# A change to a kernel

A Trainium2 kernel in raw Bass. Each change is traced through the code before it is run; then its result is given, and at the end why.

## The kernel

This version passes the check below. Parts that the changes do not touch are left out, as marked.

~~~python
import numpy as np
import concourse.bass as bass
from concourse import mybir
from contextlib import ExitStack
F32 = mybir.dt.float32
F32R = mybir.dt.float32r
BF16 = mybir.dt.bfloat16
U32 = mybir.dt.uint32
I32 = mybir.dt.int32
ACT = mybir.ActivationFunctionType
ALU = mybir.AluOpType
AX = mybir.AxisListType.X
P = 128
B, S, E = 4, 256, 256
KT = E // P
TPB = S // P
NT = B * TPB
# ... lines 18 to 39 left out
PAIRS = H1 // 2
# ... lines 41 to 77 left out
def build(nc, d, xs, ys, out):
    with ExitStack() as ctx:
# ... lines 80 to 92 left out
            def cut(self, *shape, dt=F32):
                n = int(np.prod(shape))
                words = -(-n // 2) if dt == BF16 else n
                assert self.at + words <= self.words, (self.at, words, self.words)
                v = arena[:, self.base + self.at:self.base + self.at + words]
                self.at += words
                if dt != F32:
                    v = v.bitcast(dt)
                names = " ".join("abcd"[:len(shape)])
                if len(shape) == 1:
                    return v
                return v.rearrange(f"p ({names}) -> p {names}", **dict(zip("abcd", shape)))
        PS = [ctx.enter_context(nc.psum_tensor(f"bank{i}", [P, 512], F32)) for i in range(8)]
# ... lines 106 to 142 left out
        arena = sb("arena", [P, N2 + N1 + N3])
        U2, U1, U3 = Region(0, N2), Region(N2, N1), Region(N2 + N1, N3)
# ... lines 145 to 157 left out
        w_vo = U1.cut(PAIRS, E)
# ... lines 159 to 162 left out
        U1.start(KT * H1 * P + PAIRS * E)
        w_qh = U1.cut(KT, H1, P)
        U1.start(w_qr_at)
        dx = [U1.cut(2, KT, S), U1.cut(2, KT, S)]
        w_f32 = U2.cut(3, 2 * FF)
        U2.start(0)
        w_oh = U2.cut(H1, E)
        qT = U3.cut(2, KT, S)
        kmask = U3.cut(2, KT, 8, S)
        sm = U3.cut(4, 4, P)
        PT = U3.cut(4, 4, P)
        U3.start(0)
        pair = lambda *shape: [U3.cut(*shape), U3.cut(*shape)]
        xq = pair(KT, S)
        xk = pair(KT, S)
        xv = pair(TPB, E)
        prob = U3.cut(KEYS + 1)[:, 0:KEYS]
        probT = pair(CB + TPB, P)
        ek_at = U3.at
        kf_lo = U3.cut(3, 2 * E)
        kf_at = U3.at
        kf_hi = U3.cut(2, 2 * E)
        xo = U3.cut(E)
        xoT = U3.cut(KT, P)
        fr = U3.cut(E)
        fq = U3.cut(NT, E, dt=BF16)
        U3.start(ek_at)
        m1 = U3.cut(KT, E + 2)
        U3.start(kf_at)
        m1T = U3.cut(KT, E)
        U3.start(2560)
        fqT = U3.cut(2, KT, S, dt=BF16)
        sg = U3.cut(2, 512)
        hh = U3.cut(2, FF)
        hr = U3.cut(FF)
        hq = U3.cut(2, FF, dt=BF16)
        hqT = U3.cut(2, FF // P, P, dt=BF16)
        U3.start(0)
        cT = U3.cut(S)
        cR = U3.cut(2, TPB, LAT)
        kg = U3.cut(2, KV1, S)
# ... lines 204 to 210 stand in the diff
        qf = late.cut(2, KT, S)
        eat = late.cut(2, KT, S)
        eav = late.cut(2, TPB, E)
        late.start(9984 - (NE * EXP_W - N2 - N1))
        gate = late.cut(B, KT, S)
        router_at = late.at
        late.start(0)
        xg = late.cut(2, E)
        xgT = late.cut(2, KT, P)
        sa = late.cut(FI)
        hs = late.cut(FI)
        hT = late.cut(FM, P)
        yt = late.cut(2, E)
        late.start(router_at)
        rt = late.cut(NT, NE)
        rt2 = late.cut(NT, NE)
        wgt = late.cut(NT, NE)
        slots = late.cut(NT, NE)
        rtop = late.cut(NT)
        rsm = late.cut(NT)
        rsi = late.cut(NT)
        shi = late.cut(NT)
        ssm = late.cut(NT)
        w_lo, w_hi = late.cut(NT), late.cut(NT)
        rcmp = late.cut(TPB, NE, NE)
        rcm2 = late.cut(TPB, NE, NE)
        kept16 = late.cut(NT, NE, dt=BF16)
        before16 = late.cut(P, dt=BF16)
        ones16 = late.cut(P, dt=BF16)
        tok_rows = late.cut(2, NT, dt=U32)
        out_rows = late.cut(2, NT, dt=U32)
        chosen = late.cut(NT, NE)
        etiles = late.cut(NE)
        eends = late.cut(NE)
        eskip = late.cut(NE)
        tcmp = late.cut(TILES, NE)
        tab = late.cut(2, TILES)
        table = late.cut(2, TILES, dt=I32)
# ... lines 249 to 261 left out
        names = """ld_const ld_x ld_xrow ld_attn0 ld_x0 ld_x1 ld_ctxT ld_ctxR ld_ffn ld_lat ld_cbias ld_wq ld_wo ld_out
            const_set ln_var ln_rstd ln_done xT_raw xT_done
# ... lines 264 to 270 left out
            d_t d_t_sb d_o d_o_sb d_y
# ... lines 272 to 276 left out
        G = {n: sem(n) for n in names}
# ... lines 278 to 294 left out
        def _(sp):
            def load(dst, src, s):
                sp.dma_start(dst, src).then_inc(G[s], 16)
# ... lines 298 to 304 left out
                load(w_x0[:, n, :, :], d[f"w_x0_{n}"], "ld_x0")
            def load_ctxT(b):
                load(ctxT[LO], d["ctxT"][b], "ld_ctxT")
            def load_ctxR(b):
                src = d["ctx"][b]
                load(ctxR[LO][:, 0:CB - 1, 0:E], src[0:(CB - 1) * P, :].rearrange("(t p) e -> p t e", p=P), "ld_ctxR")
                load(ctxR[LO][0:CLAST, CB - 1, 0:E], src[(CB - 1) * P:CTX, :], "ld_ctxR")
            load_ctxT(0)
            load_ctxR(0)
            for n in range(5):
                load(w_x1[:, n, :, :], d[f"w_x1_{n}"], "ld_x1")
            load(bg[:, :], d["bg"], "ld_x1")
            for n in range(3):
                load(w_f32[:, n, :], d[f"w_f{n}"], "ld_ffn")
            sp.wait_ge(G["const_set"], 6)
            xs_tiles = xs.rearrange("(t p) e -> p t e", p=P)
            for at in range(0, ROWS // P, NT):
                n = min(NT, ROWS // P - at)
                load(xs_tiles[:, at:at + n, :], zeros.unsqueeze(1).broadcast_to([P, n, E]), "ld_zero")
            load(w_kvc[:, :, :], d["w_kvc"], "ld_lat")
            load(w_ki[:, :, 0:LAT], d["eye4"], "ld_lat")
            load(w_kr[:, :, :], d["w_kr"], "ld_lat")
            load(w_kd[:, :, :], d["w_kd"], "ld_lat")
            load(w_vd[:, :, :], d["w_vd"], "ld_lat")
            load(w_rt[:, :, :], d["w_rt"], "ld_lat")
            for b in range(1, B):
                sp.wait_ge(G["b_s"], 4 * TPB * b)
                sp.wait_ge(G["x_k"], CP * b)
                load_ctxT(b)
                sp.wait_ge(G["b_o"], TPB * b)
                sp.wait_ge(G["x_m1"], CP * b)
                load_ctxR(b)
            sp.wait_ge(G["w_tern"], 3)
            load(w_oh, d["w_oh"], "ld_wo")
            sp.wait_ge(G["b_o"], 2 * B)
            load(w_qT, d["w_qT"], "ld_wq")
            load(w_qr, d["w_qr"], "ld_wq")
            for n in range(NE):
# ... lines 343 to 349 stand in the diff
                row = sp.value_load(table[0:1, 1, bass.ds(i, 1)], min_val=0, max_val=ROWS - P)
                sp.dma_start(xg[:, slot, :], xs[bass.ds(row, P), :]).then_inc(G[f"m_x{slot}"], 16)
            def store_rows(i, slot):
                sp.wait_ge(G["m_y_sb"], i + 1)
                sp.dma_start(ys[bass.ds(i * P, P), :], yt[:, slot, :]).then_inc(G[f"m_st{slot}"], 16)
            def m_step(i, slot, first=False, last=False):
                if not last:
                    sp.wait_ge(G["m_xT"], i + 1)
                    load_rows(i + 2, slot)
                if not first:
                    store_rows(i - 1, 1 - slot)
            sp.wait_ge(G["r_table"], 2)
            sp.wait_ge(G["r_scat"], 16 * TOPK * NT)
            load_rows(0, 0)
            load_rows(1, 1)
            m_step(0, 0, first=True)
            m_step(1, 1)
            m_step(2, 0)
            with sp.Fori(1, TILES // 2 - 1) as h:
                m_step(h * 2 + 1, 1)
                m_step(h * 2 + 2, 0)
            m_step(TILES - 2, 1, last=True)
            m_step(TILES - 1, 0, last=True)
            store_rows(TILES - 1, 0)
            sp.wait_ge(G["m_st0"], 16 * (TILES // 2 + 1))
            sp.wait_ge(G["m_st1"], 16 * (TILES // 2))
            for t in range(NT):
                sp.wait_ge(G["ln_done"], 5 * NT + t + 1)
                sp.dma_start(out[t * P:(t + 1) * P, :], x_row[:, t, :]).then_inc(G["ld_out"], 16)
            sp.wait_ge(G["ld_out"], 16 * NT)
        @block.gpsimd
        def _(pool):
            g = nc.gpsimd
            g.memset(vpad, 0.0).then_inc(G["const_set"], 1)
            g.memset(ones[:, :], 1.0).then_inc(G["const_set"], 1)
            g.memset(magic[:, :], MAGIC).then_inc(G["const_set"], 1)
            g.memset(mhalf[:, :], -0.5).then_inc(G["const_set"], 1)
            pool.wait_ge(G["const_set"], 2)
# ... lines 388 to 394 left out
            def rstd_of(n):
                s = n % 4
                pool.wait_ge(G["ln_var"], n + 1)
# ... lines 398 to 413 left out
            for b in range(B):
                if b > 0:
                    rstd_of(NT + 2 * b - 1)
                for n in range(CP * b, CP * (b + 1)):
                    words = 2 * E if n % CP < CP - 1 else E
                    pool.wait_ge(G["x_kf_hi"], n + 1)
                    low, high = r32(kf_lo[:, n % 3, 0:words]), r32(kf_hi[:, n % 2, 0:words])
                    g.tensor_tensor(low, kf_lo[:, n % 3, 0:words], high.bitcast(F32), ALU.subtract).then_inc(G["x_kf_lo"], 1)
                rstd_of(NT + 2 * b)
            rstd_of(2 * NT - 1)
            def rotate(dst, src, parts, heads, half):
                cos = cst[0:parts, C_COS:C_COS + heads * RH].rearrange("p (h r) -> p h r", h=heads)
                sin = cst[0:parts, C_SIN:C_SIN + heads * RH].rearrange("p (h r) -> p h r", h=heads)
                x1, x2 = src[:, :, 0:RH], src[:, :, RH:RD]
                o1, o2 = dst[:, :, 0:RH], dst[:, :, RH:RD]
                t = w_rot[0:parts, 0:heads, :]
                o, a1, b1, op = ((o1, x1, x2, ALU.subtract), (o2, x2, x1, ALU.add))[half]
                for dst1, p0, p1, f in ((o, a1, cos, ALU.mult), (t, b1, sin, ALU.mult), (o, o, t, op)):
                    g.tensor_tensor(dst1, p0, p1, f).then_inc(G["d_rot"], 1)
                    rots[0] += 1
                    pool.wait_ge(G["d_rot"], rots[0])
            rots = [0]
            pool.wait_ge(G["ld_lat"], 96)
            pool.wait_ge(G["ld_wq"], 32)
            for n in range(NT):
                if n < 2:
                    rotate(w_ki[:, :, LAT:P], w_kr[:, :, :], LAT, KV1, n)
                elif n < 2 + 2 * KT:
                    k, half = divmod(n - 2, 2)
                    rotate(w_qe[:, k, :, LAT:P], w_qr[:, k, :, :], P, H1, half)
                rstd_of(2 * NT + n)
            def norm_p(p):
                for h in (2 * p, 2 * p + 1):
                    pool.wait_ge(G["d_rinv"], h + 1)
                    for j, (a, z) in enumerate(((0, 1), (1, 3))):
                        g.tensor_scalar(dp[:, h % 6, a:z, :], dp[:, h % 6, a:z, :], dri[:, h % 8, j:j + 1], 1.0,
                                        ALU.mult, ALU.mult).then_inc(G["d_norm"], 1)
            for p in range(B * PAIRS + 1):
# ... lines 452 to 458 stand in the diff
                rstd_of(3 * NT + 2 * (B - 1) + t)
            for b in range(B + 2):
                if b < B:
                    for t in range(TPB):
                        rstd_of(4 * NT + 2 * b + t)
                if b >= 2:
                    pool.wait_ge(G["r_rows"], 2 * b - 2)
                for t in range(2 * b - 4, 2 * b - 2) if b >= 2 else ():
                    for c in range(TOPK):
                        g.indirect_dma_start(xs, bass.IndirectOffsetOnAxis(ap=tok_rows[:, c, t:t + 1], axis=0),
                                             x_row[:, t, :], None).then_inc(G["r_scat"], 16)
            pool.wait_ge(G["r_out_rows"], 2)
            pool.wait_ge(G["m_st0"], 16 * (TILES // 2 + 1))
            pool.wait_ge(G["m_st1"], 16 * (TILES // 2))
            for t in range(NT):
                for c, o in enumerate((y_lo, y_hi)):
                    g.indirect_dma_start(o[:, t, :], None, ys,
                                         bass.IndirectOffsetOnAxis(ap=out_rows[:, c, t:t + 1], axis=0)).then_inc(G[y_got[t // 2]], 16)
            for n in range(5 * NT, 6 * NT):
                rstd_of(n)
        @block.scalar
        def _(act):
            a = nc.scalar
            act.wait_ge(G["const_set"], 8)
            def xT_copy(stage, b):
                n = stage * B + b
                act.wait_ge(G["xT_raw"], n + 1)
                a.activation(xT[:, :, b * S:(b + 1) * S], PS_xT[stage][:, :].rearrange("p (k t) -> p k t", k=KT),
                             ACT.Copy).then_inc(G["xT_done"], 1)
            def a_query(b):
                act.wait_ge(G["a_q"], b + 1)
                a.activation(qT[:, b % 2, :, :], PS[5][:, :].rearrange("p (k t) -> p k t", k=KT), ACT.Copy,
                             scale=float(D0) ** -0.5).then_inc(G["a_q_sb"], 1)
            def a_values(b, bank, at, w):
                a.activation(vpad[:, b % 2, w, :].rearrange("p (h c) -> p h c", c=D0P)[:, :, 0:D0],
                             PS[bank][:, at:at + E].rearrange("p (h c) -> p h c", c=D0), ACT.Copy).then_inc(G["a_v_sb"], 1)
            def a_keys1(b, g):
                act.wait_ge(G["a_k1v0"], b + 1)
                for h in range(4 * g, 4 * g + 4):
                    a.activation(kmask[:, b % 2, 1, h, :], PS[5][:, 0:S], ACT.Copy, scale=hmask[:, h:h + 1]).then_inc(G["a_k1_sb"], 1)
            def a_outT(b, f):
# ... lines 500 to 502 left out
                a.activation(oT[:, 2 * f:2 * f + 2, :], PS[7][:, :].rearrange("p (k t) -> p k t", k=2), ACT.Copy).then_inc(G["a_o_sb"], 1)
# ... lines 504 to 507 left out
            for n in range(FILLS * B + 8):
# ... lines 509 to 518 left out
                if 3 <= n < FILLS * B + 3 and n % 2 == 0:
                    act.wait_ge(G["a_pt"], n - 2)
                    a.activation(PT[:, (n - 3) % 4, :, :], PS[4][:, :].rearrange("p (h q) -> p h q", h=4),
                                 ACT.Copy).then_inc(G["a_pt_odd"], 1)
# ... lines 523 to 536 left out
            def hi(out, src, s, **k):
                a.activation(r32(out), src, ACT.Copy, **k).then_inc(G[s], 1)
# ... lines 539 to 557 left out
            def b_oT(u):
                act.wait_ge(G["b_ot"], u + 1)
                a.activation(xoT, PS[7 if u % 2 else 6][:, 0:KT * P].rearrange("p (k t) -> p k t", k=KT),
                             ACT.Copy).then_inc(G["b_ot_sb"], 1)
# ... lines 562 to 587 left out
            for b in range(B):
# ... lines 589 to 609 left out
                a.activation(m1T, PS[6][:, :].rearrange("p (k t) -> p k t", k=KT), ACT.Copy).then_inc(G["x_m1T_sb"], 1)
# ... lines 611 to 624 left out
            def d_folded(t):
                act.wait_ge(G["d_w"], t + 1)
                a.activation(w_qe[:, :, 2 * t:2 * t + 2, 0:LAT],
                             PS[7][:, 0:2 * KT * LAT].rearrange("p (k h c) -> p k h c", k=KT, h=2),
                             ACT.Copy).then_inc(G["d_w_sb"], 1)
                a.activation(w_vo[:, t, :], PS[7][:, 256:256 + E], ACT.Copy).then_inc(G["d_w_sb"], 1)
            def d_latent(b):
                act.wait_ge(G["d_c"], b + 1)
                a.activation(cT[0:LAT, :], PS[7][0:LAT, 0:S], ACT.Copy).then_inc(G["d_c_sb"], 1)
                a.activation(cR[:, b % 2, :, :], PS[7][:, S:S + TPB * LAT].rearrange("p (t c) -> p t c", t=TPB),
                             ACT.Copy).then_inc(G["d_c_sb"], 1)
            def d_keys(b, h):
                act.wait_ge(G["d_k"], 2 * b + h + 1)
                a.activation(kg[:, b % 2, 2 * h:2 * h + 2, :], PS[7][:, :].rearrange("p (h q) -> p h q", h=2), ACT.Copy,
                             scale=SC1).then_inc(G["d_k_sb"], 1)
            def f_rowsT(b):
                act.wait_ge(G["f_qT"], b + 1)
                a.activation(fqT[:, b % 2, :, :], PS[0][:, 0:S].bitcast(BF16).rearrange("p (k t) -> p k t", k=KT),
                             ACT.Copy).then_inc(G["f_qT_sb"], 1)
# ... lines 644 to 655 left out
            for t in range(NT + 1):
                if t > 0:
                    act.wait_ge(G["f_hqT"], t)
                    a.activation(hqT[:, (t - 1) % 2, :, :], PS[5][:, :].bitcast(BF16).rearrange("p (k t) -> p k t", k=FF // P),
                                 ACT.Copy).then_inc(G["f_hqT_sb"], 1)
                if t + 1 < NT:
                    f_gate(t + 1)
                if t < NT:
                    act.wait_ge(G["f_hsc"], t + 1)
                    a.activation(hr, hh[:, t % 2, :], ACT.Identity, scale=fh[:, t % 2, 3:4],
                                 bias=magic[:, :]).then_inc(G["f_hround"], 1)
                if t == 1:
                    f_round(NT - 2)
                    f_round(NT - 1)
                if 0 < t < NT:
                    d_folded(t - 1)
                if t % TPB == 0 and t // TPB + 1 < B:
                    f_rowsT(t // TPB + 1)
                if t >= 3 and t % TPB:
                    xT_copy(1, t // TPB - 1)
            def d_split_x(b):
                if b >= 2:
                    act.wait_ge(G["d_q"], PAIRS * (b - 1))
                hi(dx[HI][:, b % 2, :, :], xT[:, :, b * S:(b + 1) * S], "hi_part")
            def d_split_w(q):
                hi(w_qh[:, :, 2 * q:2 * q + 2, :], w_qe[:, :, 2 * q:2 * q + 2, :], "hi_part")
            d_folded(NT - 1)
            act.wait_ge(G["d_rot"], 6 * (1 + KT))
            act.wait_ge(G["xT_done"], B + 1)
            d_split_x(0)
            d_latent(0)
            act.wait_ge(G["d_w"], NT)
            act.wait_ge(G["d_w_sb"], 2 * NT)
            d_split_w(0)
            d_keys(0, 0)
            xT_copy(1, B - 1)
            act.wait_ge(G["xT_done"], 2 * B)
            d_split_w(1)
            d_keys(0, 1)
# ... lines 695 to 703 stand in the diff
                    d_split_x(b + 1)
                if p + 2 < PAIRS:
                    d_split_w(p + 2)
                if p < NP:
                    for h in (2 * p, 2 * p + 1):
                        for j, (at, z) in enumerate(((0, 1), (1, 3))):
                            if j == 0:
                                act.wait_ge(G["d_max"], 2 * h + 2)
                            a.activation(dp[:, h % 6, at:z, :],
                                         PS[2 + h % 2][:, at * P:z * P].rearrange("p (c k) -> p c k", k=P), ACT.Exp,
                                         bias=dmx[:, h % 8, j:j + 1],
                                         accum_out=dsm[:, h % 8, j:j + 1]).then_inc(G["d_exp"], 1)
                if 2 <= p < NP + 2:
                    for h in (2 * p - 4, 2 * p - 3):
                        act.wait_ge(G["d_t"], h + 1)
# ... lines 719 to 726 stand in the diff
                for k in range(KT):
                    a.activation(gate[:, b, k, :], PS[b][:, k * S:(k + 1) * S], ACT.Sigmoid, bias=bg[:, k:k + 1]).then_inc(G["e_sig"], 1)
            def e_exp(b):
                act.wait_ge(G["e_q"], b + 1)
                a.activation(eq[:, b % 2, :], PS[4 + b % 2][:, :], ACT.Exp).then_inc(G["e_exp"], 1)
            def r_tanh(b):
                act.wait_ge(G["r_log"], b + 1)
                a.activation(rt[:, 2 * b:2 * b + 2, :], PS[7][:, 0:TPB * NE].rearrange("p (t e) -> p t e", t=TPB), ACT.Tanh,
                             scale=1.0 / CAP).then_inc(G["r_act"], 1)
            def r_exp(b):
                act.wait_ge(G["r_v"], b + 1)
                a.activation(rt[:, 2 * b:2 * b + 2, :], rt2[:, 2 * b:2 * b + 2, :], ACT.Exp, scale=CAP).then_inc(G["r_exp"], 1)
            for b in range(B - 1):
                e_gate(b)
            xT_copy(2, B - 1)
            e_gate(B - 1)
            e_exp(0)
            for b in range(B + 2):
                if b >= 2:
                    r_exp(b - 2)
                if b + 1 < B:
                    e_exp(b + 1)
                if 1 <= b <= B:
                    xT_copy(3, b - 1)
                    r_tanh(b - 1)
            def m_rows(i, slot, used=None):
                act.wait_ge(G["m_y"], i + 1)
                if used is not None:
                    act.wait_ge(G[f"m_st{slot}"], used)
                a.activation(yt[:, slot, :], PS[4][:, 0:E], ACT.Copy).then_inc(G["m_y_sb"], 1)
            def m_tokens(i, slot):
                act.wait_ge(G["m_xT"], i + 1)
                a.activation(xgT[:, slot, :, :], PS[5][:, 0:KT * P].rearrange("p (k t) -> p k t", k=KT),
                             ACT.Copy).then_inc(G["m_xT_sb"], 1)
            def m_step(i, h, slot, first=False, last=False, used=True):
                act.wait_ge(G["m_g"], i + 1)
                if not first:
                    act.wait_ge(G["m_h"], i)
# ... lines 765 to 780 left out
        def _(dve):
# ... lines 782 to 787 left out
            def ln_begin(n, add):
                s = n % 4
                link(add(res[:, s, :]))
                link(v.bn_stats(stats[:, s, :], res[:, s, :]))
                v.bn_aggr(mv[:, s, :], stats[:, s, :]).then_inc(G["ln_var"], 1)
# ... lines 793 to 797 left out
            def add_rows(bank, at, t):
                return lambda o: v.tensor_tensor(o, PS[bank][:, at:at + E], x_row[:, t, :], ALU.add)
# ... lines 800 to 806 left out
            for n in range(FILLS * B + 8):
# ... lines 808 to 818 left out
                if i == 6 and b > 0:
# ... lines 820 to 822 left out
                    for t in range(TPB):
                        ln_begin(2 * (b - 1) + t, add_rows(5, t * E, 2 * (b - 1) + t))
# ... lines 825 to 878 left out
            def b_ln(u):
                dve.wait_ge(G["b_y"], u + 1)
                ln_begin(NT + u, add_rows(7 if u % 2 else 6, 0, u))
# ... lines 882 to 972 left out
                dve.wait_ge(G["f_hround"], t + 1)
                v.tensor_scalar(hq[:, j, :], hr, MAGIC, QMAX, ALU.subtract, ALU.min).then_inc(G["f_hq"], 1)
            def f_out(t):
                n = 2 * NT + t
                dve.wait_ge(G["f_y"], t + 1)
                ln_begin(n, lambda o: v.scalar_tensor_tensor(out=o, in0=PS[6][:, 0:E], scalar=fh[:, t % 2, 4:5],
                                                             in1=x_row[:, t, :], op0=ALU.mult, op1=ALU.add))
            def d_split_x(b):
                dve.wait_ge(G["hi_part"], 3 * B + (PAIRS + 1 + b if b else 1))
                lo(dx[LO][:, b % 2, :, :], xT[:, :, b * S:(b + 1) * S], dx[HI][:, b % 2, :, :], "lo_part")
            def d_split_w(q):
                dve.wait_ge(G["hi_part"], 3 * B + q + 2)
                pair = w_qe[:, :, 2 * q:2 * q + 2, :]
                lo(pair, pair, w_qh[:, :, 2 * q:2 * q + 2, :], "lo_part")
            for t in range(NT + 1):
                if t < NT:
                    f_hidden(t)
                if t == 0:
                    for n in (NT - 2, NT - 1):
                        ln_end(NT + n)
                    for n in (NT - 2, NT - 1):
                        f_scales(n)
                    f_factors(NT - TPB, NT)
                if t > 0:
                    f_out(t - 1)
                if t < NT:
                    f_hidden_quant(t)
                else:
                    d_split_x(0)
                if t == 1:
                    f_quant(NT - 2)
                    f_quant(NT - 1)
                if t > 0:
                    ln_end(2 * NT + t - 1)
            def d_query(p):
                dve.wait_ge(G["d_q"], p + 1)
                v.tensor_copy(qe[:, p % 3, :, :], PS[1 - p % 2][:, :].rearrange("p (h q) -> p h q", h=2)).then_inc(G["d_q_sb"], 1)
            def d_rinv(p):
# ... lines 1011 to 1020 stand in the diff
            d_query(0)
            for p in range(NP + 1):
                b, q = divmod(p, PAIRS)
                if p + 2 < PAIRS:
                    d_split_w(p + 2)
                if q == 6 and b + 1 < B:
                    d_split_x(b + 1)
                if p + 1 < NP:
                    d_query(p + 1)
                if p < NP:
                    for h in (2 * p, 2 * p + 1):
                        dve.wait_ge(G["d_s"], h + 1)
                        bank = PS[2 + h % 2]
                        v.tensor_reduce(dmx[:, h % 8, 0:1], bank[:, 0:P], AX, ALU.max, negate=True).then_inc(G["d_max"], 1)
# ... lines 1035 to 1046 stand in the diff
                link(v.tensor_reduce(shi[:, at], slots[:, at, :], AX, ALU.max))
                link(v.tensor_reduce(ssm[:, at], slots[:, at, :], AX, ALU.add))
                v.tensor_scalar(o[:, 1, at], shi[:, at], -1.0, None, ALU.add).then_inc(G[s], 1)
                v.scalar_tensor_tensor(out=o[:, 0, at], in0=ssm[:, at], scalar=-1.0, in1=shi[:, at],
                                       op0=ALU.add, op1=ALU.subtract).then_inc(G[s], 1)
            def r_top(b):
                at = slice(2 * b, 2 * b + 2)
                dve.wait_ge(G["r_act"], b + 1)
                link(v.tensor_reduce(rtop[:, at], rt[:, at, :], AX, ALU.max))
                v.tensor_tensor(rt2[:, at, :], rt[:, at, :], each(rtop, at), ALU.subtract).then_inc(G["r_v"], 1)
            def each(x, at):
                return x[:, at].unsqueeze(2).broadcast_to([P, TPB, NE])
            def r_choose(b):
                at = slice(2 * b, 2 * b + 2)
                dve.wait_ge(G["r_exp"], b + 1)
                link(v.tensor_reduce(rsm[:, at], rt[:, at, :], AX, ALU.add))
                link(v.reciprocal(rsi[:, at], rsm[:, at]))
                link(v.tensor_tensor(wgt[:, at, :], rt[:, at, :], each(rsi, at), ALU.mult))
                other = wgt[:, at, :].unsqueeze(2).broadcast_to([P, TPB, NE, NE])
                own = wgt[:, at, :].unsqueeze(3).broadcast_to([P, TPB, NE, NE])
                link(v.tensor_tensor(rcm2, other, own, ALU.is_equal))
                link(v.tensor_tensor(rcm2, rcm2, tri.unsqueeze(1).broadcast_to([P, TPB, NE, NE]), ALU.mult))
                link(v.tensor_tensor(rcmp, other, own, ALU.is_gt))
                link(v.tensor_tensor(rcmp, rcmp, rcm2, ALU.add))
                link(v.tensor_reduce(rt2[:, at, :], rcmp, AX, ALU.add))
                link(v.tensor_scalar(rt2[:, at, :], rt2[:, at, :], float(TOPK), None, ALU.is_lt))
                v.tensor_copy(kept16[:, at, :], rt2[:, at, :]).then_inc(G["r_kept"], 1)
                link(v.tensor_tensor(wgt[:, at, :], wgt[:, at, :], rt2[:, at, :], ALU.mult))
            def r_place(b):
                at = slice(2 * b, 2 * b + 2)
                dve.wait_ge(G["r_count"], b + 1)
                first = cst[:, C_EROW:C_EROW + NE].unsqueeze(1).broadcast_to([P, TPB, NE])
                link(v.tensor_tensor(slots[:, at, :], PS[7][:, TPB * NE:2 * TPB * NE].rearrange("p (t e) -> p t e", t=TPB),
                                     first, ALU.add))
                link(v.tensor_tensor(slots[:, at, :], slots[:, at, :], rt2[:, at, :], ALU.mult))
                pair_rows(tok_rows, at, "r_rows")
            def r_weights():
                every = shi.unsqueeze(2).broadcast_to([P, NT, NE])
                link(v.tensor_tensor(chosen, slots, every, ALU.is_equal))
# ... lines 1086 to 1092 left out
            def e_ln(b):
                dve.wait_ge(G["e_y"], b + 1)
                for t in range(TPB):
                    ln_begin(4 * NT + 2 * b + t, add_rows(3, t * E, 2 * b + t))
# ... lines 1097 to 1186 left out
            for t in range(NT + 1):
                if t < NT:
                    ln_begin(5 * NT + t, add_experts(t))
# ... lines 1190 to 1192 left out
        def _(pe):
            def mm(o, w, x, start=True, stop=True, **k):
                return nc.tensor.matmul(o, w, x, start=start, stop=stop, **k)
            def project(o, w, x):
                for k in range(KT):
                    ins = mm(o, w(k), x(k), start=k == 0, stop=k == KT - 1)
                return ins
            def to_xT(stage, b):
                pe.wait_ge(G["ln_done"], (0, 2, 3, 4)[stage] * NT + 2 * b + 2)
                for k in range(KT):
                    for t in range(TPB):
                        ins = mm(PS_xT[stage][:, k * S + t * P:k * S + (t + 1) * P], x_row[:, 2 * b + t, k * P:(k + 1) * P],
# ... lines 1205 to 1207 left out
            def a_query_key(b):
# ... lines 1209 to 1212 left out
                elif b > 1:
                    pe.wait_ge(G["ln_var"], 2 * (b - 1))
# ... lines 1215 to 1226 left out
            def a_scores(n):
# ... lines 1228 to 1239 left out
                if t == 0:
                    mm(o[:, :], ident16[:, :], mask, stop=False)
                    ins = mm(o[:, :], q[:, 0:P], k[:, :, 0:P], start=False)
                else:
                    for c in range(2):
                        mm(o[c * WIN:(c + 1) * WIN, :], ident16[:, c * WIN:(c + 1) * WIN], mask, stop=False)
                    for c in range(2):
                        ins = mm(o[c * WIN:(c + 1) * WIN, :], q[:, P + c * WIN:P + (c + 1) * WIN],
                                 k[:, :, (c + 1) * WIN:(c + 1) * WIN + P], start=False)
                ins.then_inc(G["a_s"], 1)
            def a_transpose(n):
# ... lines 1251 to 1253 left out
                for h in range(4):
                    ins = mm(PS[3 + n % 2][:, h * P:(h + 1) * P], sm[:, n % 4, h, :], ident, is_transpose=True)
                ins.then_inc(G["a_pt"], 1)
            def a_output(n):
# ... lines 1258 to 1263 left out
                for h in range(4):
                    for w, lo, hi in ((0, 0, P),) if t == 0 else ((1, P, P + WIN), (2, P + WIN, S)):
                        head = (8 * f + 4 * g + h) * D0P
                        ins = mm(PS[7][h * D0P:(h + 1) * D0P, g * S + lo:g * S + hi], vpad[:, b % 2, w, head:head + D0P],
# ... lines 1268 to 1270 left out
            def a_project_out(b):
# ... lines 1272 to 1278 left out
                for t in range(TPB):
                    for k in range(last + 1):
                        ins = mm(PS[5][:, t * E:(t + 1) * E], oT[:, k, t * P:(t + 1) * P], w_o0[:, k, :], start=k == 0, stop=k == last)
# ... lines 1282 to 1316 left out
            def split(o, w, x, start=True, stop=True):
                mm(o, r32(w[HI]), r32(x[HI]), start=start, stop=False)
                mm(o, r32(w[HI]), r32(x[LO]), start=False, stop=False)
                return mm(o, r32(w[LO]), r32(x[HI]), start=False, stop=stop)
# ... lines 1321 to 1359 left out
            def b_transpose(u, c):
# ... lines 1361 to 1366 left out
                for j in range(4 if c < 3 else 3):
                    n = 4 * c + j
                    lo, hi = key_block(n)
                    ins = mm(PS[4 + c % 2][0:hi - lo, j * P:(j + 1) * P], prob[:, lo:hi], ident, is_transpose=True)
# ... lines 1371 to 1388 left out
            def b_outT(u):
# ... lines 1390 to 1392 left out
                for k in range(KT):
                    ins = mm(PS[7 if u % 2 else 6][:, k * P:(k + 1) * P], xo[:, k * P:(k + 1) * P], ident, is_transpose=True)
# ... lines 1395 to 1399 left out
            def x_keys(b):
# ... lines 1401 to 1423 left out
                pe.wait_ge(G["ln_var"], NT + 2 * b)
# ... lines 1425 to 1441 left out
            def x_transpose(b):
                pe.wait_ge(G["x_m1_sb"], 2 * b + 2)
                for k in range(KT):
                    for h in range(KT):
                        ins = mm(PS[6][:, k * S + h * P:k * S + (h + 1) * P], m1[:, h, k * P:(k + 1) * P], ident, is_transpose=True)
# ... lines 1447 to 1453 left out
            def f_transpose(b):
# ... lines 1455 to 1460 left out
                for k in range(KT):
                    for t in range(TPB):
                        ins = mm(o[:, k * S + t * P:k * S + (t + 1) * P], fq[:, TPB * b + t, k * P:(k + 1) * P], ident16[:, :], is_transpose=True)
# ... lines 1464 to 1480 left out
            for b in range(B):
# ... lines 1482 to 1503 left out
                if b < 3:
                    pe.wait_ge(G["w_abs"], b + 1)
                    pe.wait_ge(G["ln_var"], NT + 2 * b + 1)
                    mm(PS[6][:, 0:1], ones[:, :], wabs[:, b:b + 1]).then_inc(G["w_sum"], 1)
# ... lines 1508 to 1511 left out
            def f_hiddenT(t):
# ... lines 1513 to 1518 left out
                for k in range(FF // P):
                    ins = mm(o[:, k * P:(k + 1) * P], hq[:, t % 2, k * P:(k + 1) * P], ident16[:, :], is_transpose=True)
                ins.then_inc(G["f_hqT"], 1)
            def f_down(t):
                pe.wait_ge(G["f_hqT_sb"], t + 1)
                pe.wait_ge(G["ln_var"], 2 * NT - 1 if t == 0 else 2 * NT + t)
                for k in range(FF // P):
                    ins = mm(PS[6][:, 0:E], hqT[:, t % 2, k, :], w_ff[:, 2, k * E:(k + 1) * E], start=k == 0, stop=k == FF // P - 1)
                ins.then_inc(G["f_y"], 1)
            def d_fold(t):
                if t == 0:
# ... lines 1530 to 1532 left out
                    pe.wait_ge(G["ln_var"], 2 * NT)
# ... lines 1534 to 1536 left out
                for k in range(KT):
                    for i in range(2):
                        at = (2 * k + i) * LAT
                        mm(PS[7][:, at:at + LAT], w_qT[:, 2 * t + i, k * P:(k + 1) * P], w_kd[:, g, :])
                for i in range(2):
                    ins = mm(PS[7][i * LAT:(i + 1) * LAT, 256:256 + E], w_vd[:, g, :], w_oh[:, 2 * t + i, :])
                ins.then_inc(G["d_w"], 1)
            def d_latent(b):
                seq = lambda k: xT[:, k, b * S:(b + 1) * S]
                pe.wait_ge(G["xT_done"], B + b + 1)
                if b == 0:
                    pe.wait_ge(G["d_w_sb"], 2 * PAIRS)
                elif b == 1:
                    pe.wait_ge(G["d_k_sb"], 2)
                else:
                    pe.wait_ge(G["ln_var"], 3 * NT + 2 * (b - 1))
# ... lines 1553 to 1557 left out
            def d_keys(b, h):
# ... lines 1559 to 1561 left out
                for i in range(2):
                    ins = mm(PS[7][:, i * S:(i + 1) * S], w_ki[:, 2 * h + i, :], cT[0:LAT, :])
# ... lines 1564 to 1577 left out
            def d_query(p):
                b, q = divmod(p, PAIRS)
# ... lines 1580 to 1586 left out
                pe.wait_ge(G["lo_part"], 3 * B + (PAIRS + 1 + b if b else q + 2))
# ... lines 1588 to 1594 left out
            d_latent(0)
            d_keys(0, 0)
            pe.wait_ge(G["xT_done"], 2 * B - 1)
            to_xT(1, B - 1)
            d_query(0)
            d_keys(0, 1)
            def d_scores(h):
                p, b, g = h // 2, h // H1, (h % H1) // (H1 // KV1)
                pe.wait_ge(G["d_q_sb"], p + 1)
                pe.wait_ge(G["d_k_sb"], 2 * b + 2)
                o = PS[2 + h % 2]
                if h < 2:
                    pe.wait_ge(*((G["f_h"], 2 * NT) if h == 0 else (G["f_sig"], 2 * NT)))
                else:
                    pe.wait_ge(G["d_exp"], 2 * (h - 2) + 2)
                q = qe[:, p % 3, h % 2, :]
                k = kg[:, b % 2, g, :]
                mm(o[:, 0:3 * P], ident16[:, :], cbias[:, :], stop=False)
                mm(o[:, 0:P], q[:, 0:P], k[:, 0:P], start=False, stop=False)
                mm(o[:, P:3 * P], q[:, P:S], k, start=False, stop=True).then_inc(G["d_s"], 1)
            def d_transpose(h):
                pe.wait_ge(G["d_norm"], 2 * h + 2)
                if h < 2:
                    pe.wait_ge(*((G["f_h"], 2 * NT) if h == 0 else (G["f_hqT_sb"], NT)))
                else:
                    pe.wait_ge(G["d_t_sb"], h - 1)
                for c in range(3):
                    ins = mm(PS[4 + h % 2][:, c * P:(c + 1) * P], dp[:, h % 6, c, :], ident, is_transpose=True)
                ins.then_inc(G["d_t"], 1)
            def d_values(p):
                b = p // PAIRS
                pe.wait_ge(G["d_t_sb"], 2 * p + 2)
                if p == 0:
                    pe.wait_ge(G["ln_var"], 3 * NT)
                else:
                    pe.wait_ge(G["d_o_sb"], p)
                for h in (2 * p, 2 * p + 1):
                    o = PS[6][(h % 2) * LAT:(h % 2 + 1) * LAT, :]
# ... lines 1633 to 1660 stand in the diff
                    d_scores(2 * p)
                    d_scores(2 * p + 1)
                if 2 <= p < NP + 2:
                    d_transpose(2 * p - 4)
                    d_transpose(2 * p - 3)
                if 3 <= p < NP + 3:
                    d_values(p - 3)
            def e_feature_rows(bank, b, n, s):
                pe.wait_ge(G["xT_done"], 2 * B + b + 1)
                for f in range(KT):
                    ins = project(PS[bank][:, f * S:(f + 1) * S], lambda k: w_x1[:, n, k, f * P:(f + 1) * P],
                                  lambda k: xT[:, k, b * S:(b + 1) * S])
                ins.then_inc(G[s], 1)
            def e_gate(b):
                if b == 0:
                    pe.wait_ge(G["d_q_sb"], NP)
                elif b == 2:
                    pe.wait_ge(G["d_exp"], 4 * NP)
                e_feature_rows(b, b, 3, "e_g")
            def e_query(b):
                pe.wait_ge(*((G["e_qf"], b - 1) if b >= 2 else (G["d_t_sb"], 2 * NP)))
                e_feature_rows(4 + b % 2, b, 2, "e_q")
            def e_attend(b):
                pe.wait_ge(G["e_qf"], b + 1)
                pe.wait_ge(*((G["e_av"], 2 * b) if b else (G["e_sig"], 4)))
                for t in range(TPB):
                    for f in range(KT):
                        ins = mm(PS[t][:, f * (P + HT):(f + 1) * (P + HT)], qf[:, b % 2, f, t * P:(t + 1) * P], kvd[:, b, f, :])
                    ins.then_inc(G["e_nd"], 1)
            def e_transpose(b):
                pe.wait_ge(G["e_av"], 2 * b + 2)
                pe.wait_ge(*((G["e_at"], b) if b else (G["e_sig"], 6)))
                for k in range(KT):
                    for t in range(TPB):
                        ins = mm(PS[2][:, k * S + t * P:k * S + (t + 1) * P], eav[:, b % 2, t, k * P:(k + 1) * P], ident, is_transpose=True)
                ins.then_inc(G["e_avT"], 1)
            def e_out(b):
                pe.wait_ge(G["e_at"], b + 1)
                pe.wait_ge(*((G["ln_var"], 4 * NT + 2 * b) if b else (G["e_sig"], 8)))
# ... lines 1700 to 1710 left out
            def r_count(b):
# ... lines 1712 to 1718 left out
                for t in range(2 * b, 2 * b + 2):
                    at = TPB * NE + t % 2 * NE
                    o = PS[7][:, at:at + NE]
                    for u in range(t):
                        mm(o, ones16, kept16[:, u, :], start=u == 0, stop=False)
                    ins = mm(o, before16, kept16[:, t, :], start=t == 0)
                if b == B - 1:
                    at = 2 * TPB * NE
                    for t in range(NT):
                        ins = mm(PS[7][:, at:at + NE], ones16, kept16[:, t, :], start=t == 0, stop=t == NT - 1)
# ... lines 1729 to 1731 left out
            pe.wait_ge(G["ln_var"], 4 * NT)
# ... lines 1733 to 1735 left out
            for b in range(B + 2):
# ... lines 1737 to 1742 left out
                if 1 <= b <= B:
                    pe.wait_ge(*((G["xT_done"], 3 * B + b - 1) if b > 1 else (G["d_o_sb"], NP)))
# ... lines 1745 to 1750 left out
            def m_tokens(slot, count):
                pe.wait_ge(G[f"m_x{slot}"], count)
                for k in range(KT):
                    ins = mm(PS[5][:, k * P:(k + 1) * P], xg[:, slot, k * P:(k + 1) * P], ident, is_transpose=True)
# ... lines 1755 to 1759 left out
            def m_hiddenT(i):
                pe.wait_ge(G["m_h"], i + 1)
                for m in range(FM):
                    ins = mm(PS[2][:, m * P:(m + 1) * P], hs[:, m * P:(m + 1) * P], ident, is_transpose=True)
                ins.then_inc(G["m_hT"], 1)
            def m_down(i, e, free=True):
# ... lines 1766 to 1768 left out
                for m in range(FM):
                    at = 2 * KT * FI + m * E
                    ins = mm(PS[4][:, 0:E], hT[:, m, :], w_all[:, bass.ds(e, 1), at:at + E], start=m == 0, stop=m == FM - 1)
# ... lines 1772 to 1838 left out
~~~

## The check

Each version is built for the chip and then run in the instruction-level simulator with its race detector on. The run must end, and the outputs must be finite and agree with the reference within bounds. A version can fail by a data race, a semaphore race, a deadlock, NaN or inf, wrong values, a read of memory that it has not written, or a refusal by the build. The simulator fills memory that was never written with NaN and refuses most reads of bytes that still belong to an earlier tile.

## Change 1, to the kernel above

~~~diff
--- before.py
+++ after.py
@@ -204,7 +204,8 @@
         qe = U3.cut(3, 2, S)
         dp = U3.cut(6, 3, P)
         dpT = U3.cut(4, 3 * P)
-        doT = U3.cut(PAIRS, S)
+        DO_RING = PAIRS + 2
+        doT = U3.cut(DO_RING, S)
         w_all = arena[:, 0:NE * EXP_W].rearrange("p (e w) -> p e w", e=NE)
         late = Region(NE * EXP_W, N2 + N1 + N3 - NE * EXP_W)
         eq = late.cut(2, 512)
@@ -343,7 +344,7 @@
                 if n == 0:
                     sp.wait_ge(G["d_w"], NT)
                 if (n + 1) * EXP_W > N2 >= n * EXP_W:
-                    sp.wait_ge(G["d_y"], B)
+                    sp.wait_ge(G["d_y"], NT)
                     sp.wait_ge(G["d_o"], B * PAIRS)
                 load(w_all[:, n, :], d["w_exp"][:, n, :], "ld_exp")
             def load_rows(i, slot):
@@ -452,7 +453,7 @@
                 b, q = divmod(p, PAIRS)
                 if p > 0:
                     norm_p(p - 1)
-                if q == 5 and b > 0:
+                if q == 6 and b > 0:
                     for t in range(TPB):
                         rstd_of(3 * NT + 2 * (b - 1) + t)
             for t in range(TPB):
@@ -695,9 +696,9 @@
             NP = B * PAIRS
             for p in range(NP + 4):
                 b, q = divmod(p, PAIRS)
-                if q == 4 and b + 1 < B:
+                if q == 5 and b + 1 < B:
                     d_latent(b + 1)
-                if q == 5 and b + 1 < B:
+                if q == 6 and b + 1 < B:
                     d_keys(b + 1, 0)
                     d_keys(b + 1, 1)
                 if q == 6 and b + 1 < B:
@@ -719,8 +720,8 @@
                         a.activation(dpT[:, h % 4, :], PS[4 + h % 2][:, 0:3 * P], ACT.Copy).then_inc(G["d_t_sb"], 1)
                 if 3 <= p < NP + 3:
                     act.wait_ge(G["d_o"], p - 2)
-                    a.activation(doT[:, (p - 3) % PAIRS, :], PS[6][:, 0:S], ACT.Copy).then_inc(G["d_o_sb"], 1)
-                if q == 6 and b > 0:
+                    a.activation(doT[:, (p - 3) % DO_RING, :], PS[6][:, 0:S], ACT.Copy).then_inc(G["d_o_sb"], 1)
+                if q == 7 and b > 0:
                     xT_copy(2, b - 1)
             def e_gate(b):
                 act.wait_ge(G["e_g"], b + 1)
@@ -1011,10 +1012,9 @@
                 for h in (2 * p, 2 * p + 1):
                     dve.wait_ge(G["d_exp"], 2 * h + 2)
                     v.reciprocal(dri[:, h % 8, :], dsm[:, h % 8, :]).then_inc(G["d_rinv"], 1)
-            def d_ln(b):
-                dve.wait_ge(G["d_y"], b + 1)
-                for t in range(TPB):
-                    ln_begin(3 * NT + 2 * b + t, add_rows(7, t * E, 2 * b + t))
+            def d_ln(t):
+                dve.wait_ge(G["d_y"], t + 1)
+                ln_begin(3 * NT + t, add_rows(7, t % TPB * E, t))
             NP = B * PAIRS
             d_split_w(0)
             d_split_w(1)
@@ -1035,12 +1035,13 @@
                         v.tensor_reduce(dmx[:, h % 8, 1:2], bank[:, P:3 * P], AX, ALU.max, negate=True).then_inc(G["d_max"], 1)
                 if p > 0:
                     d_rinv(p - 1)
-                if q == 3 and b > 0:
-                    d_ln(b - 1)
-                if q == 5 and b > 0:
+                if q in (3, 4) and b > 0:
+                    d_ln(2 * (b - 1) + q - 3)
+                if q == 6 and b > 0:
                     for t in range(TPB):
                         ln_end(3 * NT + 2 * (b - 1) + t)
-            d_ln(B - 1)
+            d_ln(NT - 2)
+            d_ln(NT - 1)
             for t in range(TPB):
                 ln_end(3 * NT + 2 * (B - 1) + t)
             def pair_rows(o, at, s):
@@ -1633,28 +1634,33 @@
                     mm(o[:, 0:S], cR[:, b % 2, 0, :], dpT[:, h % 4, 0:S], stop=False)
                     ins = mm(o[:, P:S], cR[:, b % 2, 1, :], dpT[:, h % 4, S:3 * P], start=False)
                 ins.then_inc(G["d_o"], 1)
-            def d_out(b):
+            def d_out(t):
+                b = t // TPB
                 pe.wait_ge(G["d_o_sb"], PAIRS * (b + 1))
-                if b > 0:
+                if t % TPB == 0 and b > 0:
                     pe.wait_ge(G["xT_done"], 2 * B + b)
-                for t in range(TPB):
-                    for i in range(PAIRS):
-                        ins = mm(PS[7][:, t * E:(t + 1) * E], doT[:, i, t * P:(t + 1) * P], w_vo[:, i, :], start=i == 0, stop=i == PAIRS - 1)
+                if t % TPB == 1:
+                    pe.wait_ge(G["ln_var"], 3 * NT + t)
+                for i in range(PAIRS):
+                    ins = mm(PS[7][:, t % TPB * E:(t % TPB + 1) * E], doT[:, (PAIRS * b + i) % DO_RING, t % TPB * P:(t % TPB + 1) * P], w_vo[:, i, :],
+                             start=i == 0, stop=i == PAIRS - 1)
                 ins.then_inc(G["d_y"], 1)
             pe.wait_ge(G["ld_cbias"], 16)
             NP = B * PAIRS
             for p in range(NP + 4):
                 b, q = divmod(p, PAIRS)
                 if q == 3 and b > 0:
-                    d_out(b - 1)
-                if q == 4 and b + 1 < B:
+                    d_out(2 * (b - 1))
+                if (q == 4 and 0 < b < B) or p == NP + 3:
+                    d_out(2 * (b - 1) + 1)
+                if q == 5 and b + 1 < B:
                     d_latent(b + 1)
                 if p + 1 < NP:
-                    if q == 5 and b + 1 < B:
+                    if q == 6 and b + 1 < B:
                         d_keys(b + 1, 0)
                         d_keys(b + 1, 1)
                     d_query(p + 1)
-                if q == 6 and b > 0:
+                if q == 7 and b > 0:
                     pe.wait_ge(*((G["d_k_sb"], 2 * b + 4) if b + 1 < B else (G["ln_var"], 3 * NT + 2 * b)))
                     to_xT(2, b - 1)
                 if p < NP:
~~~

### Trace

1. Hunks in order.
   - `doT` grows from `PAIRS` to `DO_RING = PAIRS + 2` slots in `U3`.
   - The SP expert load waits `d_y` at `NT` instead of `B`.
   - Pool `rstd_of` for stage 3 moves from q 5 to q 6.
   - ACT `d_latent` moves from q 4 to 5, `d_keys` from 5 to 6, and `xT_copy(2, ...)` from 6 to 7. The `doT` write is taken modulo 10.
   - DVE `d_ln` becomes per tile at q 3 and 4, with two calls in the tail. `ln_end` moves to q 6.
   - PE `d_out` becomes per tile (bank 7, `d_y`), with a new `ln_var` wait for odd tiles. `d_latent`, `d_keys` and `to_xT` shift one trip each.

2. Constants. `w_vo[:, t, :]` is filled for `t` 0..7 and `d_w_sb` is waited at both `2 * PAIRS` and `2 * NT`, so PAIRS = 8, H1 = 16 and NP = 32. LAT = 64 follows from `2 * KT * LAT` meeting column 256. `d_keys` fills `kg` at `2 * h` for h 0 and 1, so KV1 = 4.

3. Space in `U3`, in words: cT 256, cR 256, kg 2048, qe 1536, dp 2304, dpT 1536, which is 7936. The old `doT` ended at 9984 and the new one ends at 10496. The attention layout of the same region needs qT 1024 + kmask 8192 + sm 2048 + PT 2048 = 13312, so `cut`'s assertion holds.

4. `late.start(9984 - (NE * EXP_W - N2 - N1))` puts `gate` at U3 word 9984, exactly at the old end. Slots 8 and 9 of `doT` now lie on `gate[:, 0]`, 512 words. Can the gate write meet a live `doT` slot? For batch 3 the pairs 24..31 sit in slots 4..9, 0, 1, so slots 8 and 9 hold pairs 28 and 29 and are read by `d_out(6)` and `d_out(7)`. ACT `e_gate(0)` runs after `act.wait_ge(G["e_g"], b + 1)`. The PE `e_gate` is defined and called after the p loop, hence behind `d_out(7)`. The Trainium skill's TensorE page says MATMULs start and complete in program order, so `e_g` at 1 implies those reads are over. ACT's own earlier slot writes are ordered by `d_o_sb` into `d_out`, then `e_g` back. The overlap is closed.

5. Who used words 9984..10495 before? In the feed-forward layout, starting at 2560 with FF = 1024: fqT 512, sg 1024, hh 2048, hr 1024, hq 1024, hqT 1024, ending at 9216. `fq` or `fr` of the earlier layout may reach there, since KEYS is not printed. Slot 8 is first written for pair 8 at p = 11, after `d_o` 9. PE `d_values(0)` waited `ln_var` at 24, and the PE transposes of `fq` precede it. The last DVE quantizations precede `ln_var` 24 on the DVE queue. Nothing earlier can still be live. Router buffers start at 9984 + 2048 = 12032, beyond 10496.

6. Ring reuse. ACT writes pair n at trip n + 3 into slot n % 10 after `d_o` n + 1. Pair 10 (trip 13, q 5) overwrites pair 0. `d_out(0)` is issued at p = 11 and `d_out(1)` at p = 12, both before `d_values(10)` at p = 13. Pairs 8 and 9 (trips 11 and 12) go to the free slots 8 and 9. In the middle, pair 18 at p = 21 overwrites pair 8, after `d_out(2)` at 19 and `d_out(3)` at 20. Last, pair 26 at p = 29 overwrites pair 16, after `d_out(4)` at 27 and `d_out(5)` at 28. The reader's index `(PAIRS * b + i) % DO_RING` gives the written slots, and `d_o_sb` at `PAIRS * (b + 1)` covers all eight pairs.

7. Bank 7 between the two tiles. Odd `d_out(1)` waits `ln_var` at 25. `ln_begin(24)` reads columns 0..255 in its add, and its last instruction raises `ln_var` to 25. So the PE write of columns 256..511 does not meet the DVE read. Its `start=True` clears the bits of the bank, but tile 0's group has stopped and been consumed. `d_ln(1)` waits `d_y` 2.

8. Bank 7 into the even tile. For b > 0, `xT_done` at 8 + b: `d_out(6)` waits 11, which is `xT_copy(2, 2)` at p = 31. `d_out(0)` has no such wait. The last users are `d_keys(1, 0)` and `d_keys(1, 1)` at p = 6. `d_scores(16)` at p = 8 waits `d_k_sb` at 4, which covers both copies. Closed by that wait.

9. Bank 7 afterwards. `d_latent(2)` at p = 13 waits `ln_var` 26, raised by `d_ln(1)` at p = 12. `d_keys` follows at p = 14; its own waits are left out, but its distance from latent is the same one trip. `to_xT(2, 0)` at p = 15 waits `d_k_sb` 6, which is reached when ACT finishes batch 2's keys. For b = 3 it waits `ln_var` 30, reached at p = 28.

10. Does the shifted order deadlock? PE at q 4 blocks on DVE's q 3 normalization. That needs `d_s` of q 3 and `d_exp` of q 2, both earlier. PE at q 5 needs DVE q 4, which needs `d_y` and `d_s` of q 4. ACT at q 6 runs keys, then `d_split_x`; the keys need PE q 6, which needs DVE up to q 5 only, while DVE's q 6 split waits for ACT q 6. This chain has no loop. Pool q 6 does `norm_p(p - 1)`, fed by DVE's `d_rinv` in q 6 before `ln_end`, then `rstd_of` with `ln_var` already there. `to_xT` at q 7 needs `ln_done` from DVE q 6.

11. Do the shifted keys still come in time? Batch b + 1's first scores are at the next q 0, two trips after q 6. The writes to `cR` and `kg` of parity b + 1 now come later than before, and batch b - 1's last values end at q 2. Both are satisfied.

12. Tail. At p = 35, b = 4 and q = 3, so `d_out(6)` runs, then `p == NP + 3` gives `d_out(7)`. Pair 31 was copied at p = 34, so `d_o_sb` 32 arrives. `d_out(7)` waits `ln_var` 31. DVE ends its loop at p = 32 and runs `d_ln(6)` on `d_y` 7, giving 31, then `d_ln(7)` on `d_y` 8. Each of the eight tiles is produced once: q 3 gives 0, 2, 4, 6 and q 4 gives 1, 3, 5, with 7 in the tail. The guard `0 < b < B` keeps q 4 of b = 0 out.

13. Expert load. `d_y` now totals 8, and the wait at `NT` is the full count, so `w_vo` in `U1` is overwritten only after `d_out(7)`. Residual buffers `res[:, n % 4]` hold two tiles at a time, ended at q 6 before the next q 3. No value is lost there.

14. Weighing. No fault follows from the printed lines. The riskiest new access is `doT` slots 8 and 9 over `gate[:, 0]`, closed by `act.wait_ge(G["e_g"], b + 1)` behind in-order PE matmuls. Next is the odd tile's write to bank 7, closed by `pe.wait_ge(G["ln_var"], 3 * NT + t)`. The forecast is a pass, with some doubt for the unprinted waits in `d_keys`.

Verdict before the run: it passes the check (chance of passing: 88 in 100).

### Result

The version passed the check.

## Why change 1 passed

A near version failed with a data race:

~~~text
RaceCondition: Single-core race (core 0)
READ(arena) without proper synchronization with prior op WRITE(arena) which is Activation instruction #543, but this READ is only synchronized with Activation instructions through #536.
Prior Instruction I-1943 : ACT Activation wait:S[d_o]>=9 out=[dt.float32@arena_set+27192:[[32568, 128], [1, 256]]] in=[dt.float32@bank6_set:[[512, 128], [1, 256]], 0, 1, 0] func=ActivationFunctionType.Copy  update:S[d_o_sb]++1
[cut]
~~~

From that version to this one:

~~~diff
--- before.py
+++ after.py
@@ -205,5 +205,6 @@
         dp = U3.cut(6, 3, P)
         dpT = U3.cut(4, 3 * P)
-        doT = U3.cut(PAIRS, S)
+        DO_RING = PAIRS + 2
+        doT = U3.cut(DO_RING, S)
         w_all = arena[:, 0:NE * EXP_W].rearrange("p (e w) -> p e w", e=NE)
         late = Region(NE * EXP_W, N2 + N1 + N3 - NE * EXP_W)
@@ -720,5 +721,5 @@
                 if 3 <= p < NP + 3:
                     act.wait_ge(G["d_o"], p - 2)
-                    a.activation(doT[:, (p - 3) % PAIRS, :], PS[6][:, 0:S], ACT.Copy).then_inc(G["d_o_sb"], 1)
+                    a.activation(doT[:, (p - 3) % DO_RING, :], PS[6][:, 0:S], ACT.Copy).then_inc(G["d_o_sb"], 1)
                 if q == 7 and b > 0:
                     xT_copy(2, b - 1)
@@ -1642,5 +1643,5 @@
                     pe.wait_ge(G["ln_var"], 3 * NT + t)
                 for i in range(PAIRS):
-                    ins = mm(PS[7][:, t % TPB * E:(t % TPB + 1) * E], doT[:, i, t % TPB * P:(t % TPB + 1) * P], w_vo[:, i, :],
+                    ins = mm(PS[7][:, t % TPB * E:(t % TPB + 1) * E], doT[:, (PAIRS * b + i) % DO_RING, t % TPB * P:(t % TPB + 1) * P], w_vo[:, i, :],
                              start=i == 0, stop=i == PAIRS - 1)
                 ins.then_inc(G["d_y"], 1)
~~~

The easiest place to break is reuse of a `doT` slot, because `d_out` now reads one batch in two trips. Tile 0 reads pairs 0 to 7 at p = 11 and tile 1 reads them at p = 12. ACT copies pair 8 at p = 11, once `d_o` reaches 9.

In the near version `(p - 3) % PAIRS` puts pair 8 in slot 0. `d_out(1)` waits for `d_o_sb` at 8 and for `ln_var` at 25, and neither count follows the ninth copy, so that copy is not ordered with its read. The message shows that copy: `wait:S[d_o]>=9`, written at arena+27192. The read is not named. It is likely `d_out(1)`.

With `DO_RING` = 10, pairs 8 and 9 go to slots 8 and 9. Slot 0 is rewritten by pair 10, whose copy waits for `d_o` at 11. That count comes from `d_values(10)` at p = 13, after `d_out(1)` on PE, and the TensorE page has matmuls complete in program order. The read index `(PAIRS * b + i) % DO_RING` follows the same ring.

In the kernel before the change, one `d_out` read both tiles at q == 3, ahead of `d_values(8)` in the same trip, so eight slots were enough.

The deciding rule comes from the code: a slot's next write must be ordered after its last read, here by a wait on a count that follows that read. The message supports it.

The trace in hindsight. The forecast was right. Step 6 decided it: pair 10 at p = 13 overwrites pair 0, after `d_out(0)` at 11 and `d_out(1)` at 12. Step 14 put the `gate` overlap first, while the near version's message points at the ring of step 6. Step 3's 7936 words agree with the message: 27192 − 7936 = 19256, and 32568 − 19256 = 13312, the attention layout's size. Step 5 lacks `KEYS`; step 9 and the no-loop argument of step 10 rest partly on the unprinted waits in `d_keys`; step 8 does not see the bank of `PS_xT[2]`. The pass settles these doubts for the simulator's run; a chip was not run.

To carry over. When a reader of a ring is split over later trips while its writer keeps its pace, count the writer's slots up to the last read and check that the overwriting copy is ordered after that read, as here by a wait on a count that a later matmul of the reader's engine raises.
